# A change to a kernel

A Trainium2 kernel in raw Bass. Each change is traced through the code before it is run; then its result is given, and at the end why.

## The inputs

From the reference program:

~~~python
kernel_name = 'mk_decoder_postln_d1_seqx_r8_0d7638'
~~~

The reference program's inputs, by name, type and shape:

~~~text
x: float32 [64, 64, 256]
ctx_2048: float32 [64, 64, 256]
L0_attn_w_q: float32 [256, 256]
L0_attn_w_k: float32 [256, 256]
L0_attn_w_v: float32 [256, 256]
L0_attn_w_o: float32 [256, 256]
L0_xattn_Wq: float32 [64, 64]
L0_xattn_bq: float32 [64]
L0_xattn_Wk: float32 [64, 64]
L0_xattn_bk: float32 [64]
L0_xattn_Wv: float32 [64, 64]
L0_xattn_bv: float32 [64]
L0_xattn_Wo: float32 [64, 64]
L0_xattn_bo: float32 [64]
L0_ffn_w_gate: float32 [256, 1024]
L0_ffn_w_up: float32 [256, 1024]
L0_ffn_w_down: float32 [1024, 256]
~~~

## The kernel

This version passes the check below. Parts that the changes do not touch are left out, as marked.

~~~python
from contextlib import ExitStack
import concourse.bass as bass
from concourse import mybir
F32 = mybir.dt.float32
F16 = mybir.dt.float16
BF16 = mybir.dt.bfloat16
I32 = mybir.dt.int32
ALU = mybir.AluOpType
ACT = mybir.ActivationFunctionType
AX = mybir.AxisListType
P = 128
T = 256
SEQ = 64
# ... lines 14 to 20 left out
class It:
    def __init__(self, n, k, lo, hi, tiles):
        self.n, self.k, self.lo, self.hi, self.tiles = n, k, lo, hi, tiles
    def at(self, d):
        return It(self.n + d, (self.k + d) % 2, self.lo + d, self.hi + d, self.tiles)
    def there(self):
        inside = 0 <= self.lo < self.tiles
        assert inside == (0 <= self.hi < self.tiles)
        return inside
    def since(self, m):
        assert (self.lo >= m) == (self.hi >= m)
        return self.lo >= m
# ... lines 33 to 40 left out
        body(It(n, n % 2, n, n, tiles))
    if last > first:
        with eng.Fori(first // 2, last // 2) as j:
            for k in range(2):
                body(It(2 * j + k, k, first + k, last - 2 + k, tiles))
    for n in range(max(last, first), tiles + behind):
        body(It(n, n % 2, n, n, tiles))
def landed(sem_pair, t, times=1):
    return sem_pair[t.k], 16 * times * (t.half() + 1)
def place_constants(nc, ctx, d, W):
    def sb(name, shape, dt):
        W[name] = ctx.enter_context(nc.sbuf_tensor("w_" + name, shape, dt))
        return W[name]
    sb("ident", [P, P], F32)
    sb("ident16", [P, P], F16)
    sb("minushalf", [P, 4], F32)
    tables = [(sb("cos", [P, T], F32), d["cos"]), (sb("sin", [P, T], F32), d["sin"]),
              (sb("headmask", [96, 4], F32), d["headmask"]), (sb("bv", [P, CHB], F32), d["bv"].to_broadcast([P, CHB]))]
    late = [(t[:, :], src) for t, src in tables]
    for n in ("bq", "bqs", "bk", "bks", "bo"):
        t = sb(n, [P, 1], F32)
        late += [(t[b * CHB:(b + 1) * CHB, :], d[n]) for b in range(2)]
    W["mats"] = [sb(n, [P, P], F32) for n in ("wq", "wqs", "wk", "wks", "wv", "wo")]
    for n in ("wq", "wqs", "wk", "wks", "wv", "wo"):
        late += [(W[n][b * CHB:(b + 1) * CHB, b * CHB:(b + 1) * CHB], d[n]) for b in range(2)]
# ... lines 66 to 71 stand in the diff
    wg, wu = sb("wg", [P, 2, 4, 2, P], F32), sb("wu", [P, 2, 4, 2, P], F32)
    wd = sb("wd", [P, 2, 4, T], F32)
    ffn = [(wg[:, :, :, :, :].rearrange("p a j b m -> p a (j b m)"), d["w_gate"].rearrange("(a p) i -> p a i", p=P)),
           (wu[:, :, :, :, :].rearrange("p a j b m -> p a (j b m)"), d["w_up"].rearrange("(a p) i -> p a i", p=P)),
           (wd[:, :, :, :].rearrange("p b j e -> p b (j e)"), d["w_down"].rearrange("(b p j) e -> p b (j e)", p=P, j=4))]
    W["s_ffn"] = ctx.enter_context(nc.semaphore("w_ffn"))
    W["ffn_in"] = 16 * len(ffn)
    return late, ffn
def first_rows_b(sp, W, x1, ctx_in):
    for t in range(2):
        sp.dma_start(W["b_xin"][:, t, :], x1[t * P:(t + 1) * P, :]).then_inc(W["s_b_xin"][t], 16)
        sp.dma_start(W["b_cin"][:, t, :], ctx_in[t * P:(t + 1) * P, :]).then_inc(W["s_b_cin"][t], 16)
def first_rows_c(sp, W, x2):
    for t in range(2):
        sp.dma_start(W["c_xin"][:, t, :, :],
                     x2[4 * P * t:4 * P * (t + 1), :].rearrange("(c p) e -> p c e", p=P)).then_inc(W["s_c_xin"][t], 16)
def quantise_weights(nc, ctx, W, d, w_dram):
    names = ("q", "k", "v", "o")
    wT = ctx.enter_context(nc.sbuf_tensor("a_wT", [P, 4, 2, T], F16))
    step127 = ctx.enter_context(nc.sbuf_tensor("a_step127", [P, 4], F32))
    tables = {"headmask_a": ctx.enter_context(nc.sbuf_tensor("a_headmask", [P, 8], F32)),
              "causal": ctx.enter_context(nc.sbuf_tensor("a_causal1", [P, SEQ], F32))}
    with ExitStack() as own:
        def sb(name, shape, dt):
            return own.enter_context(nc.sbuf_tensor("q_" + name, shape, dt))
        def sem(name):
            return own.enter_context(nc.semaphore("q_" + name))
# ... lines 99 to 105 left out
        psR = own.enter_context(nc.psum_tensor("q_psR", [P, 512], F32))
        psT = [own.enter_context(nc.psum_tensor(f"q_psT{i}", [P, 1024], F16)) for i in range(4)]
        s_w = [sem("w_" + n) for n in names]
        s_ident, s_ident16, s_tables, s_zero = sem("ident"), sem("ident16"), sem("tables"), sem("zero")
        s_rows, s_ones, s_sum, s_step, s_inv = sem("rows"), sem("ones"), sem("sum"), sem("step"), sem("inv")
        s_rnd, s_low, s_int, s_turn, s_done = sem("rnd"), sem("low"), sem("int"), sem("turn"), sem("done")
        with nc.Block() as block:
# ... lines 113 to 121 left out
            def _(dve):
                nc.vector.memset(ones[:, :], 1.0).then_inc(s_ones, 1)
# ... lines 124 to 156 left out
            def _(pe):
                pe.wait_ge(s_ones, 1)
# ... lines 159 to 169 left out
def self_attention(nc, W, x, w_dram, d, x1, late, ctx_in):
    NT = x.shape[0] // P
    with ExitStack() as ctx:
        wT, step127, headmask, causal1 = quantise_weights(nc, ctx, W, d, w_dram)
        def sb(name, shape, dt):
            return ctx.enter_context(nc.sbuf_tensor("a_" + name, shape, dt))
        def psum(name, shape, dt):
            return ctx.enter_context(nc.psum_tensor("a_" + name, shape, dt))
        def sem(name):
            return ctx.enter_context(nc.semaphore("a_" + name))
        def pair(name):
            return [sem(f"{name}{k}") for k in range(2)]
        causal = sb("causal", [P, 8, SEQ], BF16)
        identb = sb("identb", [P, P], BF16)
        xin = sb("xin", [P, 2, T], F32)
        xres = sb("xres", [P, 2, T], F32)
        MAG, INV = range(2)
        scales = sb("scales", [P, 2, 2, 2], F32)
        xscale = sb("xscale", [P, 2], F32)
        vscale = sb("vscale", [P, 2], F32)
        oscale = sb("oscale", [P, 2], F32)
        amax = sb("amax", [P, 2, 2], F32)
        expscale = sb("expscale", [P, 1], F32)
        rounded = sb("rounded", [P, T], F32)
        xi = sb("xi", [P, 2, T], F16)
        xiT = sb("xiT", [P, 2, 2, P], F16)
        arow = sb("arow", [P, P], F32)
        qkT = sb("qkT", [P, 2, 2, 2, P], F32)
        kbd = sb("kbd", [P, 2, 2, 8, P], F32)
        vz = sb("vz", [P, 2, 2, 8, 34], F32)
        rowmax = sb("rowmax", [P, 2, 8], F32)
        prob = sb("prob", [P, 2, 2, 8, SEQ], F32)
        probT = sb("probT", [P, 2, 8, P], F32)
        rden = sb("rden", [P, NHA], F32)
        o = sb("o", [P, T], F32)
        oscaled = sb("oscaled", [P, T], F32)
        oi = sb("oi", [P, T], F16)
        oiT = sb("oiT", [P, 2, P], F16)
        z = sb("z", [P, 2, T], F32)
# ... lines 209 to 215 stand in the diff
        psV = psum("psV", [P, 2, T], F32)
        psS = [psum(f"psS{g}", [P, 8, SEQ], F32) for g in range(2)]
        psP = [psum(f"psP{g}", [P, 4, P], F32) for g in range(2)]
        psO = psum("psO", [P, 512], F32)
        s_init, s_zero = sem("init"), sem("zero")
        s_past_sp, s_past_dve, s_past_pool = W["s_past"]
        s_xin, s_xres = pair("xin"), pair("xres")
        s_amax, s_mag, s_xscale, s_vscale, s_inv, s_rounded, s_xi = sem("amax"), sem("mag"), sem("xscale"), sem("vscale"), sem("inv"), sem("rounded"), sem("xi")
        s_x, s_xiT, s_arow = sem("x"), sem("xiT"), sem("arow")
        s_qk, s_qkT, s_kbd, s_v, s_vz = sem("qk"), sem("qkT"), sem("kbd"), sem("v"), sem("vz")
        s_S, s_max, s_sub, s_exp = sem("S"), sem("max"), sem("sub"), sem("exp")
        s_P, s_PT, s_O, s_rden, s_o = sem("P"), sem("PT"), sem("O"), sem("rden"), sem("o")
        s_oscaled, s_oi = sem("oscaled"), sem("oi")
# ... lines 229 to 235 stand in the diff
        @block.sync
        def _(sp):
            per = -(-len(late) // 8)
            def body(it):
                t = it.at(3)
                if t.there():
                    if t.since(2):
                        sp.wait_ge(s_rounded, t.n - 1)
                    sp.sem_inc(s_past_sp, 1)
                    sp.dma_start(xin[:, t.k, :], x[bass.ds(t.n * P, P), :]).then_inc(s_xin[t.k], 16)
                if it.there():
                    t = it
                    if t.since(2):
                        sp.wait_ge(s_z, t.n - 1)
                    sp.sem_inc(s_past_sp, 1)
                    sp.dma_start(xres[:, t.k, :], x[bass.ds(t.n * P, P), :]).then_inc(s_xres[t.k], 16)
                t = it.at(-3)
                if t.there():
                    sp.wait_ge(s_xo, t.n + 1)
                    sp.sem_inc(s_past_sp, 1)
                    sp.dma_start(x1[bass.ds(t.n * P, P), :], xout[:, t.k, :]).then_inc(s_out[t.k], 16)
                k = it.n + 2 if it.lo == it.hi else 8
                if 0 <= k < 8:
                    for dst, src in late[k * per:(k + 1) * per]:
                        sp.dma_start(dst, src).then_inc(W["s_late"], 16)
                if it.lo == it.hi == NT:
                    for k in range(2):
# ... lines 263 to 270 stand in the diff
            def turn_x(t):
                pe.wait_ge(s_xi, t.n + 1)
                if t.since(1):
                    pe.wait_ge(s_arow, t.n)
                if t.since(4):
                    pe.wait_ge(s_oiT, t.n - 3)
                for a in range(2):
                    pe.transpose(psX16[:, a * P:a * P + P], xi[:, t.k, a * P:a * P + P], W["ident16"][:, :])
                pe.matmul(psX[:, 256:256 + P], scales[:, 1 - t.k, MAG, 0:1].to_broadcast([P, P]), W["ident"][:, :], start=True,
                          stop=True).then_inc(s_x, 1)
            def project_qk(t):
                pe.wait_ge(s_xiT, t.n + 1)
                if t.since(1):
                    pe.wait_ge(s_qkT, t.n)
                for i in range(2):
                    for g in range(2):
                        for a in range(2):
                            mm = pe.matmul(psQK[:, i, g, :], wT[:, i, a, g * P:g * P + P], xiT[:, t.k, a, :],
                                           start=(a == 0), stop=(a == 1))
                mm.then_inc(s_qk, 1)
            def project_v(t):
                if t.since(1):
                    pe.wait_ge(s_vz, t.n)
                if t.since(3):
                    pe.wait_ge(s_z, t.n - 2)
                for a in range(2):
# ... lines 297 to 330 left out
            def turn_o(t):
                pe.wait_ge(s_oi, t.n + 1)
                pe.wait_ge(s_arow, t.n + 4 if t.at(3).there() else NT)
# ... lines 334 to 370 left out
        def _(act):
# ... lines 372 to 406 left out
            def normalise(t):
                act.wait_ge(s_nm, t.n + 1)
                if t.since(2):
                    m, v = landed(s_out, t.at(-2))
                    act.wait_ge(m, v)
                act.activation(xout[:, t.k, :], z[:, t.k, :], ACT.Identity, scale=rstd[:, t.k, 1:2],
# ... lines 413 to 430 left out
        def _(dve):
# ... lines 432 to 521 left out
            def body(it):
# ... lines 523 to 543 left out
                if nx.there() or pv.there():
                    which = slice(0 if nx.there() else 1, 2 if pv.there() else 1)
                    made = (nx.n + 1 if nx.there() else NT) + (pv.n + 1 if pv.there() else 0)
# ... lines 547 to 576 left out
                    if t.since(1):
                        pool.wait_ge(s_xi, t.n)
                    if t.since(2):
                        pool.wait_ge(s_x, t.n - 1)
                    pool.sem_inc(s_past_pool, 1)
                    nc.gpsimd.tensor_scalar(rounded[:, :], xin[:, t.k, :], xscale[:, t.k:t.k + 1], ROUND, ALU.mult,
                                            ALU.add).then_inc(s_rounded, 1)
                    pool.wait_ge(s_rounded, t.n + 1)
                    pool.sem_inc(s_past_pool, 1)
                    nc.gpsimd.tensor_scalar(xi[:, t.k, :], rounded[:, :], -ROUND, 1.0, ALU.add, ALU.mult).then_inc(s_xi, 1)
                t = it.at(2)
                if t.there():
                    pool.wait_ge(s_qkT, t.n + 1)
                    if t.since(2):
                        pool.wait_ge(s_S, 2 * (t.n - 1))
                    pool.sem_inc(s_past_pool, 1)
                    for hh in range(8):
                        ins = nc.gpsimd.tensor_scalar(kbd[:, t.k, :, hh, :], qkT[:, t.k, 1, :, :], headmask[:, hh:hh + 1],
                                                      1.0, ALU.mult, ALU.mult)
                    ins.then_inc(s_kbd, 1)
            run(pool, body)
PE_AT = {"maxima11": 1, "sums0": 6, "swapped": 1, "qk": 2, "maxima00": 5, "maxima01": 9, "v": 10, "maxima10": 13,
         "sums1": 11, "out": 13, "result": 15}
ACT_AT = {"maxima11": 1, "sums01": 2, "row": 4, "maxima00": 5, "sums10": 6, "maxima01": 9, "sums11": 10,
          "maxima10": 13, "out": 13, "sums00": 14}
# ... lines 602 to 608 stand in the diff
            return ctx.enter_context(nc.sbuf_tensor("b_" + name, shape, dt))
        def psum(name, shape, dt):
            return ctx.enter_context(nc.psum_tensor("b_" + name, shape, dt))
        def sem(name):
            return ctx.enter_context(nc.semaphore("b_" + name))
        def pair(name):
            return [sem(f"{name}{k}") for k in range(2)]
        xin, cin = W["b_xin"], W["b_cin"]
        xres = sb("xres", [P, 2, T], F32)
        ropec = sb("ropec", [P, 2, T], F32)
        ropes = sb("ropes", [P, 2, T], F32)
        roped = sb("roped", [P, 2, T], F32)
        parts = sb("parts", [P, 2, 4, T], F16)
        dense = sb("dense", [P, 2, 2, 2, 2, T], F16)
        qbd = sb("qbd", [P, 2, 2, 2, 4, T], F16)
        vaug = sb("vaug", [P, 2, 2, 2, NHB, 32], F32)
        prob = sb("prob", [P, 4, 2, 2, T], F32)
        rowmax = sb("rowmax", [P, 2, 2, 4, 2], F32)
        shift = sb("shift", [P, 2, 2, 4, 2], F16)
        shiftT = sb("shiftT", [8, 2, 2, P], F16)
        unorm = sb("unorm", [P, 2, 2, T], F32)
        rden = sb("rden", [P, 2, 2, NHB], F32)
        onorm = sb("onorm", [P, 2, 2, CHB], F32)
        oT = sb("oT", [P, T], F32)
        z = sb("z", [P, 2, T], F32)
# ... lines 634 to 640 stand in the diff
        psM = psum("psM", [P, 512], F32)
        psN = psum("psN", [P, 512], F32)
        psN16 = psN[:, 0:64].bitcast(F16)
        s_ones, s_zero, s_vones = sem("ones"), sem("zero"), sem("vones")
        s_past_sp, s_past_dve, s_past_pool = W["s_past"]
        s_xin, s_cin, s_xres = W["s_b_xin"], W["s_b_cin"], pair("xres")
        s_qk, s_qs = sem("qk"), sem("qs")
        s_ropec, s_ropes = sem("ropec"), sem("ropes")
        s_roped, s_hi, s_lo = sem("roped"), sem("hi"), sem("lo")
        s_dense = [pair(f"dense{b}_") for b in range(2)]
        s_bd = sem("bd")
        s_v, s_vaug = sem("v"), sem("vaug")
        s_S, s_max = sem("S"), sem("max")
        s_sh = sem("sh")
        s_mT, s_mTc = sem("mT"), sem("mTc")
        s_shift = [[pair(f"shift{b}{g}_") for g in range(2)] for b in range(2)]
        s_ST, s_exp, s_PV, s_U = sem("ST"), sem("exp"), sem("PV"), sem("U")
        s_UT, s_rden, s_on = sem("UT"), sem("rden"), sem("on")
# ... lines 659 to 671 stand in the diff
                    sp.wait_ge(s_qk, t.n - 1)
                    sp.sem_inc(s_past_sp, 1)
                    sp.dma_start(xin[:, t.k, :], x1[bass.ds(t.n * P, P), :]).then_inc(s_xin[t.k], 16)
                    sp.wait_ge(s_v, t.n - 1)
                    sp.sem_inc(s_past_sp, 1)
                    sp.dma_start(cin[:, t.k, :], ctx_in[bass.ds(t.n * P, P), :]).then_inc(s_cin[t.k], 16)
                def shift_rows(t, b, g):
                    sp.wait_ge(s_mTc, 4 * t.n + 2 * b + g + 1)
                    sp.dma_start(qbd[96:97, t.k, b, g, :, :].rearrange("r h (c t) -> r (h c) t", c=2),
                                 shiftT[:, b, g, :]).then_inc(s_shift[b][g][t.k], 16)
                def dense_rows(t, b):
                    sp.wait_ge(s_lo, t.n + 1)
                    sp.sem_inc(s_past_sp, 1)
                    if t.since(2):
                        sp.wait_ge(s_ST, 16 * (t.n - 2) + 8 * b + 8)
                        sp.sem_inc(s_past_sp, 1)
                        sp.wait_ge(s_bd, 2 * (t.n - 2) + b + 1)
                        sp.sem_inc(s_past_sp, 1)
                    for g in range(2):
                        rows = slice(64 * b + 32 * g, 64 * b + 32 * g + 32)
                        for r, (lo, step) in enumerate([(1, 1), (0, 2), (1, 2)]):
                            sp.dma_start(dense[32 * r:32 * r + 32, t.k, b, g, :, :],
                                         parts[rows, t.k, lo:lo + step + 1:step, :]).then_inc(s_dense[b][t.k], 16)
                if it.at(-1).there():
                    shift_rows(it.at(-1), 1, 1)
                if it.at(1).there():
                    dense_rows(it.at(1), 0)
                if it.there():
                    shift_rows(it, 0, 0)
                t = it
                if t.there():
                    if t.since(2):
                        sp.wait_ge(s_z, t.n - 1)
                    sp.sem_inc(s_past_sp, 1)
                    sp.dma_start(xres[:, t.k, :], x1[bass.ds(t.n * P, P), :]).then_inc(s_xres[t.k], 16)
                t = it.at(-2)
                if t.there():
                    sp.wait_ge(s_xo, t.n + 1)
                    sp.sem_inc(s_past_sp, 1)
                    sp.dma_start(x2[bass.ds(t.n * P, P), :], xout[:, t.k, :]).then_inc(s_out[t.k], 16)
                if it.there():
                    shift_rows(it, 0, 1)
                if it.at(1).there():
                    dense_rows(it.at(1), 1)
                if it.there():
                    shift_rows(it, 1, 0)
                if it.lo == it.hi == 1:
                    for dst, src in ffn:
                        sp.dma_start(dst, src).then_inc(W["s_ffn"], 16)
                if it.lo == it.hi == NT:
                    for k in range(2):
# ... lines 723 to 734 stand in the diff
                    pe.wait_ge(s_bd, 2 * t.n + b + 1)
                c = 16 * t.n + 8 * b + h
                if t.since(1) or b > 0 or h >= 2:
                    pe.wait_ge(s_max, c - 1)
                for tt in range(2):
                    mm = pe.matmul(psS[h % 2][:, tt, :], qbd[0:96, t.k, b, g, hh, tt * P:tt * P + P],
                                   dense[0:96, t.k, b, g, 1, :], start=True, stop=True)
                mm.then_inc(s_S, 1)
            def shift_turn(t, b, g):
                pe.wait_ge(s_sh, 4 * t.n + 2 * b + g + 1)
                if t.since(1) or b > 0 or g > 0:
                    pe.wait_ge(s_mTc, 4 * t.n + 2 * b + g)
                if b == 0 and g == 0:
                    if t.at(2).there():
                        pe.wait_ge(s_ropes, t.n + 3)
                if b == 1 and g == 0 and t.at(1).there():
                    pe.wait_ge(s_vaug, t.n + 2)
                pe.transpose(psN16[0:8, 0:P], shift[:, b, g, :, :].rearrange("p h c -> p (h c)"),
# ... lines 753 to 758 stand in the diff
                n = 16 * t.n + 8 * b + c
                if t.since(1) or b > 0 or c >= 2:
                    pe.wait_ge(s_exp, n - 1)
                pe.matmul(psT[c % 2][:, :, :].rearrange("p a t -> p (a t)"), dense[0:97, t.k, b, g, 1, st * P:st * P + P],
                          qbd[0:97, t.k, b, g, 2 * pr:2 * pr + 2, :].rearrange("p a t -> p (a t)"),
                          start=True, stop=True).then_inc(s_ST, 1)
            def weighted(t, b, q):
                g, st = q // 2, q % 2
                u = 8 * t.n + 4 * b + q
                pe.wait_ge(s_exp, 2 * u + 2)
                if q == 0:
                    pe.wait_ge(s_vaug, t.n + 1)
                if st == 0 and (t.since(1) or b > 0):
                    pe.wait_ge(s_U, 4 * t.n + 2 * b + g - 1)
                for hh in range(4):
                    mm = pe.matmul(psO[g][32 * hh:32 * hh + 32, 0:T], vaug[:, t.k, b, st, 4 * g + hh, :],
                                   prob[:, q, hh // 2, hh % 2, :], start=(st == 0), stop=(st == 1),
                                   skip_group_check=True, tile_position=(0, 32 * hh))
                mm.then_inc(s_PV, 1)
            def unorm_turn(t, b):
                pe.wait_ge(s_U, 4 * t.n + 2 * b + 2)
                if b == 0:
                    if t.at(3).there():
                        pe.wait_ge(s_ropec, t.n + 4)
                    else:
# ... lines 784 to 864 left out
        def _(act):
# ... lines 866 to 883 left out
            def output(t):
                act.wait_ge(s_nm, t.n + 1)
                if t.since(2):
                    m, v = nth(s_out, t.at(-2))
                    act.wait_ge(m, v)
                act.activation(xout[:, t.k, :], z[:, t.k, :], ACT.Identity, scale=rstd[:, t.k, 1:2],
# ... lines 890 to 916 left out
        def _(dve):
            nc.vector.memset(dense[96:97].rearrange("p k b g i t -> p (k b g) i t")[:, :, 1, :], 1.0).then_inc(s_ones, 1)
# ... lines 919 to 1023 left out
        def _(pool):
# ... lines 1025 to 1046 left out
            def low_parts(t):
                pool.wait_ge(s_hi, t.n + 1)
                nc.gpsimd.tensor_tensor(parts[:, t.k, 0:4:3, :], roped[:, :, :], parts[:, t.k, 1:3, :],
                                        ALU.subtract).then_inc(s_lo, 1)
            def scale(t):
                pool.wait_ge(s_mv, t.n + 1)
                if t.since(2):
                    pool.wait_ge(s_xo, t.n - 1)
                pool.sem_inc(s_past_pool, 1)
                nc.gpsimd.tensor_scalar(rstd[:, t.k, 0:1], mv[:, t.k, 1:2], 1.0, EPS, ALU.mult, ALU.add).then_inc(s_ve, 1)
                pool.wait_ge(s_ve, t.n + 1)
                nc.gpsimd.tensor_tensor(rstd[:, t.k, 1:2], rstd[:, t.k, 0:1], W["minushalf"][:, 0:1],
                                        ALU.pow).then_inc(s_rs, 1)
                pool.wait_ge(s_rs, t.n + 1)
                pool.sem_inc(s_past_pool, 1)
                nc.gpsimd.tensor_scalar(rstd[:, t.k, 2:3], mv[:, t.k, 0:1], rstd[:, t.k, 1:2], -1.0, ALU.mult,
                                        ALU.mult).then_inc(s_nm, 1)
            def body(it):
                if it.at(-2).there():
                    scale(it.at(-2))
                if it.at(2).there():
                    rotated(it.at(2))
                if it.at(1).there():
                    blocks(it.at(1), 0)
                if it.at(2).there():
                    low_parts(it.at(2))
# ... lines 1073 to 1079 stand in the diff
        def sb(name, shape, dt):
            return ctx.enter_context(nc.sbuf_tensor("c_" + name, shape, dt))
        def psum(name, shape, dt):
            return ctx.enter_context(nc.psum_tensor("c_" + name, shape, dt))
        def sem(name):
            return ctx.enter_context(nc.semaphore("c_" + name))
        def pair(name):
            return [sem(f"{name}{k}") for k in range(2)]
        wg, wu, wd = W["wg"], W["wu"], W["wd"]
        gparts = sb("gparts", [P, 2, 2, 4, 2, P], F16)
        uparts = sb("uparts", [P, 2, 2, 4, 2, P], F16)
        xin = W["c_xin"]
        xres = sb("xres", [P, 2, NC, T], F32)
        xT = sb("xT", [P, 2, 2, 2, TOK], F16)
        th = sb("th", [P, 2, TOK], F32)
        sg = sb("sg", [P, 2, TOK], F32)
        h = sb("h", [P, 2, 2, 4, TOK], F32)
        key = sb("key", [P, 4, TOK], F32)
        top = sb("top", [P, 2, TOK], F32)
        low = sb("low", [P, 2, TOK], F32)
        thr = sb("thr", [P, 3, TOK], F32)
        z = sb("z", [P, 2, NC, T], F32)
        stats = sb("stats", [P, NC, 6], F32)
        mv = sb("mv", [P, 2, NC, 2], F32)
        rstd = sb("rstd", [P, 2, 3, NC], F32)
        y = sb("y", [P, 2, NC, T], F32)
        psG = [psum(f"psG{i}", [P, TOK], F32) for i in range(2)]
        psU = [psum(f"psU{i}", [P, TOK], F32) for i in range(2)]
        psX = [psum(f"psX{i}", [P, TOK], F32) for i in range(2)]
        psD = [psum(f"psD{i}", [P, 2, T], F32) for i in range(2)]
        s_past_sp, s_past_dve, s_past_pool = W["s_past"]
        s_xin, s_xres = W["s_c_xin"], pair("xres")
        s_xt, s_xh, s_xT = sem("xt"), sem("xh"), sem("xT")
        s_wh, s_wl = sem("wh"), sem("wl")
        s_g, s_u, s_th, s_sg, s_h = sem("g"), sem("u"), sem("th"), sem("sg"), sem("h")
        s_key, s_top, s_low = sem("key"), sem("top"), sem("low")
        s_t2, s_thr, s_mask, s_hm = sem("t2"), sem("thr"), sem("mask"), sem("hm")
        s_D, s_z, s_bn, s_mv = sem("D"), sem("z"), sem("bn"), sem("mv")
        s_ve, s_rs, s_mr, s_nm, s_y = sem("ve"), sem("rs"), sem("mr"), sem("nm"), sem("y")
        s_out = pair("out")
        def run(eng, body):
            pipeline(eng, body, NT, ahead=1, behind=2)
# ... lines 1122 to 1127 stand in the diff
                    sp.wait_ge(s_xt, 2 * (t.n - 1))
                    sp.sem_inc(s_past_sp, 1)
                    sp.dma_start(xin[:, t.k, :, :],
                                 x2[bass.ds(t.n * TOK, TOK), :].rearrange("(c p) e -> p c e", p=P)).then_inc(s_xin[t.k], 16)
                t = it
                if t.there():
                    if t.since(2):
                        sp.wait_ge(s_z, 4 * (t.n - 1))
                    sp.sem_inc(s_past_sp, 1)
                    sp.dma_start(xres[:, t.k, :, :],
                                 x2[bass.ds(t.n * TOK, TOK), :].rearrange("(c p) e -> p c e", p=P)).then_inc(s_xres[t.k], 16)
                t = it.at(-2)
                if t.there():
                    sp.wait_ge(s_y, 4 * t.n + 4)
                    sp.sem_inc(s_past_sp, 1)
                    sp.dma_start(out[bass.ds(t.n * TOK, TOK), :].rearrange("(c p) e -> p c e", p=P),
                                 y[:, t.k, :, :]).then_inc(s_out[t.k], 16)
            run(sp, body)
            for k in range(2):
                sp.wait_ge(s_out[k], 16 * (NT // 2))
        @block.tensor
        def _(pe):
            pe.wait_ge(W["s_ffn"], W["ffn_in"])
            def turn(t):
                m, v = landed(s_xin, t)
# ... lines 1153 to 1172 left out
                    mm.then_inc(done, 1)
            def down(t, blk):
                pe.wait_ge(s_hm, 2 * t.n + blk + 1)
                if blk == 0 and t.since(1):
                    pe.wait_ge(s_z, 4 * t.n)
                for c in range(NC):
                    for j in range(4):
                        mm = pe.matmul(psD[c // 2][:, c % 2, :], h[:, t.k, blk, j, c * P:c * P + P], wd[:, blk, j, :],
                                       start=(blk == 0 and j == 0 and c % 2 == 0), stop=(blk == 1 and j == 3),
                                       skip_group_check=True)
                mm.then_inc(s_D, 1)
            def body(it):
                if it.there():
                    for j in range(4):
                        gate_up(it, 0, j)
                if it.at(-1).there():
                    down(it.at(-1), 0)
                if it.there():
                    for j in range(4):
                        gate_up(it, 1, j)
                if it.at(1).there():
                    turn(it.at(1))
                if it.at(-1).there():
                    down(it.at(-1), 1)
            run(pe, body)
# ... lines 1198 to 1206 stand in the diff
                    if t.since(2):
                        act.wait_ge(s_u, 8 * (t.n - 1))
                    act.activation(xT[:, t.k, 0, a, :], psX[a][:, :], ACT.Copy).then_inc(s_xh, 1)
            def body(it):
                for blk in range(2):
                    if it.there():
                        for j in range(4):
                            n = 8 * it.n + 4 * blk + j
                            act.wait_ge(s_g, n + 1)
                            if it.since(1) or blk > 0 or j >= 2:
                                act.wait_ge(s_sg, n - 1)
                            act.activation(th[:, j % 2, :], psG[j % 2][:, :], ACT.Tanh,
                                           scale=0.5 / WSCALE).then_inc(s_th, 1)
                    if blk == 1 and it.at(-2).there():
                        t = it.at(-2)
                        act.wait_ge(s_nm, t.n + 1)
                        if t.since(2):
                            m, v = landed(s_out, t.at(-2))
                            act.wait_ge(m, v)
                        for c in range(NC):
                            act.activation(y[:, t.k, c, :], z[:, t.k, c, :], ACT.Identity, scale=rstd[:, t.k, 1, c:c + 1],
# ... lines 1228 to 1233 stand in the diff
            dve.wait_ge(W["s_ffn"], W["ffn_in"])
            def low_weights(j):
                for i, (w, parts) in enumerate(((wg, gparts), (wu, uparts))):
# ... lines 1237 to 1244 stand in the diff
                    nc.vector.tensor_tensor(xT[:, t.k, 1, a, :], psX[a][:, :], xT[:, t.k, 0, a, :],
                                            ALU.subtract).then_inc(s_xT, 1)
            def swiglu(t, blk, j):
                n = 8 * t.n + 4 * blk + j
                dve.wait_ge(s_th, n + 1)
                nc.vector.scalar_tensor_tensor(out=sg[:, j % 2, :], in0=th[:, j % 2, :], scalar=1.0, in1=psG[j % 2][:, :],
                                               op0=ALU.add, op1=ALU.mult).then_inc(s_sg, 1)
                dve.wait_ge(s_sg, n + 1)
                dve.wait_ge(s_u, n + 1)
                if j == 0 and t.since(2):
                    dve.wait_ge(s_D, 2 * (t.n - 2) + blk + 1)
                nc.vector.tensor_tensor(h[:, t.k, blk, j, :], sg[:, j % 2, :], psU[j % 2][:, :], ALU.mult).then_inc(s_h, 1)
            def select_a(t, blk):
                u = 2 * t.n + blk
                dve.wait_ge(s_h, 4 * u + 4)
                if t.since(1) or blk > 0:
                    dve.wait_ge(s_hm, u)
                for j in range(4):
                    ins = nc.vector.tensor_scalar(key[:, j, :].bitcast(I32), h[:, t.k, blk, j, :].bitcast(I32), 0x7FFFFFFC, 3 - j,
                                                  ALU.bitwise_and, ALU.bitwise_or)
                ins.then_inc(s_key, 1)
                dve.wait_ge(s_key, u + 1)
                nc.vector.tensor_tensor(top[:, :, :], key[:, 0:4:2, :], key[:, 1:4:2, :], ALU.max).then_inc(s_top, 1)
                nc.vector.tensor_tensor(low[:, :, :], key[:, 0:4:2, :], key[:, 1:4:2, :], ALU.min).then_inc(s_low, 1)
            def select_b(t, blk):
# ... lines 1270 to 1282 left out
                    dve.wait_ge(s_D, 2 * t.n + 2)
                    if t.since(2):
                        dve.wait_ge(s_y, 4 * (t.n - 1))
                    nc.vector.scalar_tensor_tensor(out=z[:, t.k, c, :], in0=psD[c // 2][:, c % 2, :], scalar=0.5 / WSCALE ** 2,
                                                   in1=xres[:, t.k, c, :], op0=ALU.mult, op1=ALU.add).then_inc(s_z, 1)
                for c in range(NC):
                    dve.wait_ge(s_z, 4 * t.n + c + 1)
                    nc.vector.bn_stats(stats[:, c, :], z[:, t.k, c, :]).then_inc(s_bn, 1)
                for c in range(NC):
                    dve.wait_ge(s_bn, 4 * t.n + c + 1)
                    dve.sem_inc(s_past_dve, 1)
                    ins = nc.vector.bn_aggr(mv[:, t.k, c, :], stats[:, c, :])
                ins.then_inc(s_mv, 1)
            def body(it):
                pv = it.at(-1)
                for blk in range(2):
                    before = it if blk else pv
                    for j in range(4):
                        if it.there():
                            swiglu(it, blk, j)
                        if blk == 0 and j == 0 and it.at(-2).there():
                            residual(it.at(-2))
                        if before.there():
                            if j == 1:
                                select_a(before, 1 - blk)
                            if j == 2:
# ... lines 1309 to 1314 stand in the diff
            def masked(t, blk):
                u = 2 * t.n + blk
                pool.wait_ge(s_mask, u + 1)
                for j in range(4):
                    ins = nc.gpsimd.tensor_tensor(h[:, t.k, blk, j, :], h[:, t.k, blk, j, :], key[:, j, :], ALU.mult)
                ins.then_inc(s_hm, 1)
            def scale(t):
                pool.wait_ge(s_mv, t.n + 1)
                if t.since(2):
                    pool.wait_ge(s_y, 4 * (t.n - 1))
                pool.sem_inc(s_past_pool, 1)
                nc.gpsimd.tensor_scalar(rstd[:, t.k, 0, :], mv[:, t.k, :, 1], 1.0, EPS, ALU.mult, ALU.add).then_inc(s_ve, 1)
                pool.wait_ge(s_ve, t.n + 1)
                nc.gpsimd.tensor_tensor(rstd[:, t.k, 1, :], rstd[:, t.k, 0, :], W["minushalf"][:, 0:NC],
                                        ALU.pow).then_inc(s_rs, 1)
                pool.wait_ge(s_rs, t.n + 1)
                nc.gpsimd.tensor_tensor(rstd[:, t.k, 0, :], mv[:, t.k, :, 0], rstd[:, t.k, 1, :],
                                        ALU.mult).then_inc(s_mr, 1)
                pool.wait_ge(s_mr, t.n + 1)
                pool.sem_inc(s_past_pool, 1)
                nc.gpsimd.tensor_scalar(rstd[:, t.k, 2, :], rstd[:, t.k, 0, :], -1.0, 1.0, ALU.mult,
                                        ALU.mult).then_inc(s_nm, 1)
            def body(it):
                if it.at(-1).there():
                    masked(it.at(-1), 1)
                if it.at(-2).there():
                    scale(it.at(-2))
                if it.there():
                    masked(it, 0)
            run(pool, body)
# ... lines 1345 to 1354 stand in the diff
    from concourse.bass_utils import run_bass_kernel_spmd
    a = {k: np.ascontiguousarray(v) for k, v in inputs.items()}
    B, S, E = a["x"].shape
    HID = a["L0_ffn_w_gate"].shape[1]
    dim = CHB // NHB
    inv = (1.0 / 10000.0 ** (np.arange(0, dim, 2, dtype=np.float32) / np.float32(dim))).astype(np.float32)
    angle = np.arange(T, dtype=np.float32)[None, :] * np.concatenate([inv, inv])[:, None]
    sign = np.where(np.arange(dim) < dim // 2, -1, 1).astype(np.float32)[:, None]
    rows = np.arange(P)
    consts = {
        "ident": np.eye(P, dtype=np.float32),
        "cos": np.tile(np.cos(angle), (P // dim, 1)).astype(np.float32),
        "sin": np.tile(np.sin(angle) * sign, (P // dim, 1)).astype(np.float32),
        "headmask": ((rows[:96, None] % 32) // dim == np.arange(4)[None]).astype(np.float32),
        "headmask_a": (rows[:, None] // DHA == np.arange(8)[None]).astype(np.float32),
        "causal": np.where(np.arange(SEQ)[None] <= (rows % SEQ)[:, None], 0, -1e30).astype(np.float32),
    }
    swap = np.arange(CHB).reshape(NHB, 2, dim // 2)[:, ::-1].reshape(CHB)
    W = {n: a["L0_xattn_W" + n] for n in "qkvo"}
    b = {n: a["L0_xattn_b" + n] for n in "qkvo"}
    def apart(w):
        return w.reshape(E, HID // 4, 4).transpose(0, 2, 1).reshape(E, HID)
    data = {
        "x": a["x"].reshape(B * S, E), "ctx": a["ctx_2048"].reshape(B * S, E),
        **{"attn_" + n: a["L0_attn_w_" + n] for n in "qkvo"},
# ... lines 1380 to 1386 left out
    for name, v in {**consts, **data}.items():
        v = np.ascontiguousarray(v)
        arrays[f"in_{name}_dram"] = v
        d[name] = nc.dram_tensor(f"in_{name}_dram", v.shape, mybir.dt.from_np(v.dtype), kind="ExternalInput").ap()
    out = nc.dram_tensor("out_0_dram", (B * S, E), F32, kind="ExternalOutput").ap()
    x1 = nc.dram_tensor("x1_dram", (B * S, E), F32, kind="Internal").ap()
    x2 = nc.dram_tensor("x2_dram", (B * S, E), F32, kind="Internal").ap()
    build(nc, d, x1, x2, out)
    r = run_bass_kernel_spmd(nc, [arrays], core_ids=[0])
    return r.results[0]["out_0_dram"].reshape(B, S, E)
~~~

## The check

Each version is built for the chip and then run in the instruction-level simulator with its race detector on. The run must end, and the outputs must be finite and agree with the reference within bounds. A version can fail by a data race, a semaphore race, a deadlock, NaN or inf, wrong values, a read of memory that it has not written, or a refusal by the build. The simulator fills memory that was never written with NaN and refuses most reads of bytes that still belong to an earlier tile.

## Change 1, to the kernel above

~~~diff
--- before.py
+++ after.py
@@ -66,6 +66,10 @@
     W["s_past"] = [ctx.enter_context(nc.semaphore("w_past_" + e)) for e in ("sp", "dve", "pool")]
     W["s_late"] = ctx.enter_context(nc.semaphore("w_late"))
     W["late_in"] = 16 * len(late)
+    for name in ("a_xout", "b_xout"):
+        sb(name, [P, 2, T], F32)
+    for name in ("x1", "x2"):
+        W["s_" + name] = [ctx.enter_context(nc.semaphore(f"w_{name}{k}")) for k in range(2)]
     for name, shape in (("b_xin", [P, 2, T]), ("b_cin", [P, 2, T]), ("c_xin", [P, 2, 4, T])):
         sb(name, shape, F32)
         W["s_" + name] = [ctx.enter_context(nc.semaphore(f"w_{name}{k}")) for k in range(2)]
@@ -209,7 +213,7 @@
         stats = sb("stats", [P, 2, 6], F32)
         mv = sb("mv", [P, 2, 2], F32)
         rstd = sb("rstd", [P, 2, 3], F32)
-        xout = sb("xout", [P, 2, T], F32)
+        xout = W["a_xout"]
         psX = psum("psX", [P, 512], F32)
         psX16 = psX[:, 0:128].bitcast(F16)
         psQK = psum("psQK", [P, 2, 2, P], F32)
@@ -229,7 +233,7 @@
         s_oT, s_oiT, s_Y = sem("oT"), sem("oiT"), sem("Y")
         s_z, s_bn, s_mv = sem("z"), sem("bn"), sem("mv")
         s_ve, s_rs, s_nm, s_xo = sem("ve"), sem("rs"), sem("nm"), sem("xo")
-        s_out = pair("out")
+        s_out = W["s_x1"]
         def run(eng, body):
             pipeline(eng, body, NT, ahead=3, behind=3)
         block = ctx.enter_context(nc.Block())
@@ -263,8 +267,6 @@
                         sp.wait_ge(s_out[k], 16)
                     first_rows_b(sp, W, x1, ctx_in)
             run(sp, body)
-            for k in range(2):
-                sp.wait_ge(s_out[k], 16 * (NT // 2))
         @block.tensor
         def _(pe):
             pe.wait_ge(s_init, 4)
@@ -602,7 +604,7 @@
 DVE_AT = {"maxima11": 0, "residual": 0, "variance_a": 1, "variance_b": 2, "swapped": 2, "qk": 3, "maxima00": 4,
           "inverse0": 7, "maxima01": 8, "normal0": 8, "high": 9, "values": 11, "maxima10": 12, "inverse1": 12,
           "normal1": 13}
-def cross_attention(nc, W, x1, ctx_in, x2, ffn):
+def cross_attention(nc, W, x1, ctx_in, x2, ffn, rows_in):
     NT = x1.shape[0] // P
     with ExitStack() as ctx:
         def sb(name, shape, dt):
@@ -634,7 +636,7 @@
         stats = sb("stats", [P, 2, 6], F32)
         mv = sb("mv", [P, 2, 2], F32)
         rstd = sb("rstd", [P, 2, 3], F32)
-        xout = sb("xout", [P, 2, T], F32)
+        xout = W["b_xout"]
         psS = [psum(f"psS{i}", [P, 2, T], F32) for i in range(2)]
         psT = [psum(f"psT{i}", [P, 2, T], F32) for i in range(2)]
         psO = [psum(f"psO{i}", [P, 512], F32) for i in range(2)]
@@ -659,13 +661,15 @@
         s_OT, s_oT, s_Y = sem("OT"), sem("oTc"), sem("Y")
         s_z, s_bn, s_mv = sem("z"), sem("bn"), sem("mv")
         s_ve, s_rs, s_nm, s_xo = sem("ve"), sem("rs"), sem("nm"), sem("xo")
-        s_out = pair("out")
+        s_out = W["s_x2"]
         def run(eng, body):
             pipeline(eng, body, NT, ahead=2, behind=2)
         nth = landed
         block = ctx.enter_context(nc.Block())
         @block.sync
         def _(sp):
+            for k in range(2):
+                sp.wait_ge(W["s_x1"][k], rows_in)
             def body(it):
                 t = it.at(2)
                 if t.there() and t.since(2):
@@ -723,12 +727,9 @@
                         sp.wait_ge(s_out[k], 16 * 4)
                     first_rows_c(sp, W, x2)
             run(sp, body)
-            for k in range(2):
-                sp.wait_ge(s_out[k], 16 * (NT // 2))
         @block.tensor
         def _(pe):
             pe.wait_ge(W["s_late"], W["late_in"])
-            pe.wait_ge(s_ones, 1)
             def scores(t, b, h):
                 g, hh = h // 4, h % 4
                 if h == 0:
@@ -753,6 +754,8 @@
                              W["ident16"][:, :]).then_inc(s_mT, 1)
             def scores_t(t, b, c):
                 g, st, pr = c // 4, c // 2 % 2, c % 2
+                if not t.since(1) and b == 0 and c == 0:
+                    pe.wait_ge(s_ones, 1)
                 if c % 4 == 0:
                     m, v = nth(s_shift[b][g], t)
                     pe.wait_ge(m, v)
@@ -1073,7 +1076,7 @@
                 if it.at(1).there():
                     blocks(it.at(1), 1)
             run(pool, body)
-def feed_forward(nc, W, x2, out):
+def feed_forward(nc, W, x2, out, rows_in):
     NC, TOK = 4, 4 * P
     NT = x2.shape[0] // TOK
     with ExitStack() as ctx:
@@ -1122,6 +1125,8 @@
         block = ctx.enter_context(nc.Block())
         @block.sync
         def _(sp):
+            for k in range(2):
+                sp.wait_ge(W["s_x2"][k], rows_in)
             def body(it):
                 t = it.at(1)
                 if t.there() and t.since(2):
@@ -1198,9 +1203,10 @@
         @block.scalar
         def _(act):
             act.wait_ge(W["s_ffn"], W["ffn_in"])
-            for j in range(4):
+            def high_weights(j):
                 for w, parts in ((wg, gparts), (wu, uparts)):
                     act.activation(parts[:, 0, :, j, :, :], w[:, :, j, :, :], ACT.Copy, scale=WSCALE).then_inc(s_wh, 1)
+            high_weights(0)
             def copy_turned(t):
                 for a in range(2):
                     act.wait_ge(s_xt, 2 * t.n + a + 1)
@@ -1228,6 +1234,9 @@
                                            bias=rstd[:, t.k, 2, c:c + 1]).then_inc(s_y, 1)
                 if it.at(1).there():
                     copy_turned(it.at(1))
+                if it.hi < 0:
+                    for j in range(1, 4):
+                        high_weights(j)
             run(act, body)
         @block.vector
         def _(dve):
@@ -1237,8 +1246,7 @@
                     dve.wait_ge(s_wh, 2 * j + i + 1)
                     nc.vector.scalar_tensor_tensor(out=parts[:, 1, :, j, :, :], in0=w[:, :, j, :, :], scalar=WSCALE,
                                                    in1=parts[:, 0, :, j, :, :], op0=ALU.mult, op1=ALU.subtract).then_inc(s_wl, 1)
-            for j in range(4):
-                low_weights(j)
+            low_weights(0)
             def low_tokens(t):
                 for a in range(2):
                     dve.wait_ge(s_xh, 2 * t.n + a + 1)
@@ -1309,6 +1317,9 @@
                                 select_b(before, 1 - blk)
                 if it.at(1).there():
                     low_tokens(it.at(1))
+                if it.hi < 0:
+                    for j in range(1, 4):
+                        low_weights(j)
             run(dve, body)
         @block.gpsimd
         def _(pool):
@@ -1345,10 +1356,11 @@
 def build(nc, d, x1, x2, out):
     with ExitStack() as ctx:
         W = {}
+        rows_in = 16 * (d["x"].shape[0] // P // 2)
         late, ffn = place_constants(nc, ctx, d, W)
         self_attention(nc, W, d["x"], {n: d["attn_" + n] for n in "qkvo"}, d, x1, late, d["ctx"])
-        cross_attention(nc, W, x1, d["ctx"], x2, ffn)
-        feed_forward(nc, W, x2, out)
+        cross_attention(nc, W, x1, d["ctx"], x2, ffn, rows_in)
+        feed_forward(nc, W, x2, out, rows_in)
 def kernel(**inputs):
     import numpy as np
     import concourse.bacc as bacc
~~~

### Trace

1. The diff, in order:
 - place_constants adds a_xout and b_xout, [P,2,T] F32 (2 KiB per partition each), and semaphore pairs W["s_x1"], W["s_x2"].
 - Self attention: xout and s_out become those of W; SP loses its closing waits on 16 * (NT // 2).
 - Cross attention: new argument rows_in; xout and s_out come from W; SP opens with waits on s_x1 for rows_in; its closing waits go.
 - Cross attention, PE: the wait on s_ones moves into scores_t.
 - Feed forward: SP opens with waits on s_x2; the weight splits for j = 1..3, on ACT and DVE, move to the end of the body when it.hi < 0.
 - build computes rows_in.

2. Space. Feed forward gains 4 KiB per partition. Its large tiles are wg + wu + wd 24 KiB, gparts + uparts 16, xin + xres 16, xT 8, th + sg 8, h 32, key 8, top + low 8, thr 6, z + y 16: 142 KiB. Tables and b rows add about 12. The Trainium skill's SBUF page gives about 208 KiB usable, so this is far from the limit. Two pairs of semaphores left the inner scopes and two entered the outer one; feed forward holds four more.

3. Are the counts right? rows_in = 16 * (rows // 128 // 2). In self attention NT = x.shape[0] // P, and every store of tile t adds 16 to s_out[t.k], so each parity ends at 16 * NT/2 for even NT, the number the removed waits used. Cross attention has the same NT, since x1 has x's rows. Feed forward's own NT counts tiles of 512 rows, but rows_in is passed in from build and counts 128-row stores, which is what s_x2 counts. The values agree.

4. Can a count be met by other increments? For t.since(2), normalise has act.wait_ge on landed(s_out, t-2) before writing xout[:, t.k], and SP waits for s_xo before storing t. Hence one store per parity is in flight, and 16, 32, ... are unambiguous. rows_in is the final total. Nothing printed clears the pair, and s_x1 and s_x2 are distinct, so the second phase does not start from the first one's count.

5. Which memory is still in use when phase A ends with stores in flight? Tiles NT-2 and NT-1 may still be read from xout by DMA. Were xout in the inner context, phase B could receive its bytes. It is now a_xout, allocated on the outer ctx, and no other line names it; cross attention writes W["b_xout"]. The same holds for b_xout against feed forward's y. The other DMAs of phase A are loads whose landing its consumers wait for.

6. DRAM: who reads x1 before its stores land? first_rows_b reads rows 0 to 255 behind sp.wait_ge(s_out[k], 16), which covers tiles 0 and 1. All other reads, xin for t >= 2 and xres, are on the SP queue of phase B, behind the two new waits. The skill's DMA page says only the full completion count shows that data has landed, and the new waits are for the full count. Phase B's other engines read x1 only through b_xin and xres. The store of x2 goes to another tensor.

7. x2: first_rows_c reads rows 0 to 1023, tiles 0 to 7, four per parity, behind 16 * 4. Feed forward's loads, xin for t >= 2 and xres for all t, follow the new waits on s_x2 in SP order. The output keeps its own pair s_out and its closing waits, so the last result still lands before the end. Do the new opening waits block anybody? They depend only on DMAs already issued, so they end.

8. s_ones. The memset writes dense[96:97]. scores reads dense[0:96] and qbd[0:96], which exclude partition 96. scores_t reads dense[0:97] as its stationary operand. The new wait stands under not t.since(1), b == 0, c == 0, that is at n = 0 in scores_t's order. Is that the first such call? Its wait on s_exp for n - 1 counts the calls in that order, and PE executes its queue in program order, so later calls follow. The memset is the first DVE instruction and waits for nothing printed, so no cycle arises.

9. Feed forward's pipeline has ahead = 1, so the prologue has n = -1 with lo = hi = -1. Only there is it.hi < 0; tiles n >= 0 never repeat the splits. At n = -1 ACT runs high_weights(0), copy_turned(0), high_weights(1..3). DVE runs low_weights(0), low_tokens(0), low_weights(1..3). s_wh goes 1, 2, then 3..8 in the same j, i order, so wait 2*j + i + 1 still names the right write of parts.

10. Is there a cycle? copy_turned(0) waits for s_xt from PE's turn(0), which PE issues at n = -1 with no gate_up before it. After s_ffn the printed start of PE has only the def of turn, so no wait on the splits precedes turn. low_tokens(0) waits for s_xh from copy_turned(0). low_weights(1) waits for s_wh 3, which ACT gives after copy_turned(0). PE's gate_up(0, 0, j) comes at n = 0, and both ACT and DVE issue all splits before body 0. Each wait points backwards, so this order ends.

11. Does gate_up see gparts and uparts for j = 1..3? Before the change, all splits preceded low_tokens(0) on DVE, so a wait on s_xT alone could have carried them; now it would not. The lines of gate_up are left out. s_wl is incremented once per split by low_weights and has no wait in any printed line; PE is its only natural consumer, in those unseen lines. A wait there for 2*j + 2 or for 8 is met under both orders, and s_wl implies s_wh for the same j. The printed lines show no fault here.

12. Legality: no new instruction form appears; activations and scalar_tensor_tensor are the same, with high_weights defined before its call and low_weights before body.

13. Weighing: counts, lifetimes and prologue order all close. The riskiest access is gate_up's read of the split weights for j >= 1, resting on the unseen s_wl wait. The riskiest printed one is the x1 reload, closed by sp.wait_ge(W["s_x1"][k], rows_in). The forecast is that the version passes.

Verdict before the run: it passes the check (chance of passing: 86 in 100).

### Result

The version passed the check.

## Why change 1 passed

A near version failed with a data race:

~~~text
RaceCondition: Single-core race (core 0)
WRITE(c_h) without proper synchronization with prior op READ(b_xout) that updates w_x21 to 256, but this WRITE only waited on w_x21 >= 240. The prior op is SDMA packets on HWDGE queue of SP (qSPDynamicHW) engines 0,1,2,3,4,5,6,7,8,9,10,11,12,13,14,15 (#773 on engine 0).
Prior Instruction I-3079 :  SP DMACopy out=[dt.float32@x2_dram_set+1015808:[[256, 128], [1, 256]]] in=[dt.float32@b_xout_set+256:[[512, 128], [1, 256]]] queue=qSPDynamicHW mode=Copy oob_is_err=True cce_op=AluOpType.bypass single_packet=False ant_dge_precooked=True  update:S[w_x21]+=16
[cut]
~~~

From that version to this one:

~~~diff
--- before.py
+++ after.py
@@ -67,4 +67,6 @@
     W["s_late"] = ctx.enter_context(nc.semaphore("w_late"))
     W["late_in"] = 16 * len(late)
+    for name in ("a_xout", "b_xout"):
+        sb(name, [P, 2, T], F32)
     for name in ("x1", "x2"):
         W["s_" + name] = [ctx.enter_context(nc.semaphore(f"w_{name}{k}")) for k in range(2)]
@@ -212,5 +214,5 @@
         mv = sb("mv", [P, 2, 2], F32)
         rstd = sb("rstd", [P, 2, 3], F32)
-        xout = sb("xout", [P, 2, T], F32)
+        xout = W["a_xout"]
         psX = psum("psX", [P, 512], F32)
         psX16 = psX[:, 0:128].bitcast(F16)
@@ -635,5 +637,5 @@
         mv = sb("mv", [P, 2, 2], F32)
         rstd = sb("rstd", [P, 2, 3], F32)
-        xout = sb("xout", [P, 2, T], F32)
+        xout = W["b_xout"]
         psS = [psum(f"psS{i}", [P, 2, T], F32) for i in range(2)]
         psT = [psum(f"psT{i}", [P, 2, T], F32) for i in range(2)]
~~~

It could most easily have broken at the last stores. Cross attention no longer ends with SP's waits for `16 * (NT // 2)` on `s_out`, so its final stores may still be reading `xout` when the phase's inner `ExitStack` closes. SP's opening wait for `rows_in` in feed forward orders the reads of `x2`, but holds back no other engine at that point.

What keeps this right is `for name in ("a_xout", "b_xout"):` in `place_constants`: both buffers sit on the outer `ctx`, and later phases are given no such bytes.

The near version made them with `sb("xout", ...)` inside each phase. Its message shows `c_h` written without proper synchronization with I-3079's read of `b_xout`. Its offset 1015808 is 3968 * 256, so row 3968, tile 31, the last odd tile. The write's ordering reached only `w_x21 >= 240`, where 256 was needed; 240 likely comes from the wait that `output` makes before reusing that half for tile 31. `h` belongs to feed forward, whose printed DVE lines contain no wait on `W["s_x2"]`. The rule, that reused bytes must not be written without synchronization with the DMA reading them, is shown by the message. The message shown does not report `a_xout` in the near version, though `self_attention` scopes it the same way there.

On a chip. No chip run of this version is shown, and a pass in the simulator leaves that open.

The trace in hindsight. The forecast was right. Step 5 decided it: it names unfinished stores, the inner context as the danger and the outer allocation as the cure, which is the near version's kind of fault, there with `b_xout` and `c_h`. Steps 10 and 11 rest on left-out lines of the tensor engine: "PE is its only natural consumer" is a guess, and step 13 ranks that unseen wait as the riskiest access, above the buffer lifetime. "about 12" in step 2 is an estimate. The pass settles steps 10 and 11 for the simulator: the run ended, and no race on the split weights was reported.

To carry over. When a phase's closing wait on its output stores moves to the next phase's loading queue, check that the stores' source buffer is allocated beyond the phase, since other engines may write its reused bytes before that queue's wait orders them.
